# A change to a kernel

A Trainium2 kernel in raw Bass. Each change is traced through the code before it is run; then its result is given, and at the end why.

## The inputs

From the reference program:

~~~python
kernel_name = 'mk_adaln_ffn_d1_seqx_r8_30df48'
_drawn_inputs = setup_inputs
def setup_inputs(seed: int=0):
    np.random.seed(seed)
    _w = jnp.asarray
    def _rec_inputs():
        import jax
        import jax.numpy as jnp
        _rk = jax.random.key(seed)
        x = -7.109e-05 + 0.9999 * jax.random.normal(jax.random.fold_in(_rk, 1), (8, 128, 512), jnp.float32)
        _lenS = 128 - jax.random.randint(jax.random.fold_in(_rk, 7), (8,), 0, max(1, 128 // 4) + 1, jnp.int32)
        _lenS2 = 128 - jax.random.randint(jax.random.fold_in(_rk, 8), (8,), 0, max(1, 128 // 4) + 1, jnp.int32)
        itok_B_0_15 = jax.random.randint(jax.random.fold_in(_rk, 11), (8,), 0, 16, jnp.int32)
        return (x, itok_B_0_15)
    x, itok_B_0_15 = _rec_inputs()
    def _L0_cond_setup():
        import jax, jax.numpy as jnp
        import numpy as np
        SCALING = 16.0 / 16
        key = jax.random.key(seed)
        k1, k2, k3, k4, k5 = jax.random.split(key, 5)
        B, S, D_IN, D_OUT, R, N_ADPT = (8, 256, 512, 512, 16, 16)
        x = jax.random.normal(k1, (B, S, D_IN), dtype=jnp.float32)
        adapter_indices = jax.random.randint(k2, (B,), 0, N_ADPT, dtype=jnp.int32)
        W = jax.random.normal(k3, (D_IN, D_OUT), dtype=jnp.float32) * 0.02
        lora_A = jax.random.normal(k4, (N_ADPT, D_IN, R), dtype=jnp.float32) * 0.02
        lora_B = jax.random.normal(k5, (N_ADPT, R, D_OUT), dtype=jnp.float32) * 0.02
        return {'x': x, 'adapter_indices': adapter_indices, 'W': W, 'lora_A': lora_A, 'lora_B': lora_B}
    _L0_cond_all = _L0_cond_setup()
    _L0_cond_in = {k: v for k, v in _L0_cond_all.items() if k in ('W', 'lora_A', 'lora_B')}
    del _L0_cond_all
    def _L0_ffn_setup():
        import jax, jax.numpy as jnp
        import numpy as np
        BATCH, TOK, DIM, OUT = (4, 256, 512, 512)
        E, R, TOP_K = (8, 16, 2)
        SCALING = 16.0 / R
        key = jax.random.key(seed)
        ks = jax.random.split(key, 6)
        return {'x': jax.random.normal(ks[0], (BATCH, TOK, DIM), dtype=jnp.float32), 'W_base': jax.random.normal(ks[1], (OUT, DIM), dtype=jnp.float32) / np.sqrt(DIM), 'b_base': jax.random.normal(ks[2], (OUT,), dtype=jnp.float32) * 0.01, 'W_gate': jax.random.normal(ks[3], (E, DIM), dtype=jnp.float32) * 0.01, 'A': jax.random.normal(ks[4], (E, R, DIM), dtype=jnp.float32) / np.sqrt(DIM), 'B': jax.random.normal(ks[5], (OUT, OUT // OUT * R * 0 + R), dtype=jnp.float32)[None].repeat(E, 0) * 0.0 + jax.random.normal(ks[5], (E, OUT, R), dtype=jnp.float32) * 0.02}
    _L0_ffn_all = _L0_ffn_setup()
    _L0_ffn_in = {k: v for k, v in _L0_ffn_all.items() if k in ('W_base', 'b_base', 'W_gate', 'A', 'B')}
    del _L0_ffn_all
    return {'x': x, 'itok_B_0_15': itok_B_0_15, 'L0_cond_W': _L0_cond_in['W'], 'L0_cond_lora_A': _L0_cond_in['lora_A'], 'L0_cond_lora_B': _L0_cond_in['lora_B'], 'L0_ffn_W_base': _L0_ffn_in['W_base'], 'L0_ffn_b_base': _L0_ffn_in['b_base'], 'L0_ffn_W_gate': _L0_ffn_in['W_gate'], 'L0_ffn_A': _L0_ffn_in['A'], 'L0_ffn_B': _L0_ffn_in['B']}
def setup_inputs(seed=0):
    import zlib
    import numpy as np
    out = dict(_drawn_inputs(seed))
    spreads = {}
    factors = {'L0_ffn_b_base': 6.242, 'L0_ffn_W_gate': 7.537}
    for name, (base, spread) in spreads.items():
        noise = np.random.default_rng([zlib.crc32(name.encode()), seed]).standard_normal(out[name].shape)
        drawn = base * np.exp(spread * noise) if base else spread * noise
        out[name] = jnp.asarray(drawn.astype(out[name].dtype))
    for name, factor in factors.items():
        out[name] = (out[name] * factor).astype(out[name].dtype)
    return out
~~~

## The kernel

This version passes the check below.

~~~python
from contextlib import ExitStack
import concourse.bass as bass
from concourse import mybir
F32 = mybir.dt.float32
F32R = mybir.dt.float32r
U32 = mybir.dt.uint32
ALU = mybir.AluOpType
ACT = mybir.ActivationFunctionType
P = 128
NT = 8
D = 512
KC = D // P
R = 16
NA = 16
E = 8
ER = E * R
GH = E + ER
WIDE = GH + D
HALF = D // 2
LEFT = GH + HALF
OWN = R + LEFT
TOP = 2
PAIRS = NT // 2
Q = 64
ONES = 3 * R
ROWS = ONES + 2
COLS = Q + ROWS
FIRST = D - P
WARM_UPS = 24
X_EARLY = 4
DMA = 16
def adaln_ffn_kernel(nc, x_t, itok, fold_in, lora, ffn_b, bias, out):
    ctx = ExitStack()
    with ctx:
        def sb(name, shape, dt=F32):
            return ctx.enter_context(nc.sbuf_tensor(name, shape, dt))
        def sem(name):
            return ctx.enter_context(nc.semaphore(name))
        w_raw = sb("w_raw", [P, KC, D + WIDE])
        lora_raw = sb("lora_raw", [P, NT, 2 * KC * R])
        x_raw = sb("x_raw", [P, NT, KC, P])
        ffn_b_raw = sb("ffn_b_raw", [P, D])
        bias_raw = sb("bias_raw", [1, D])
        wt_hi = sb("wt_hi", [P, KC, D], F32R)
        wt_lo = sb("wt_lo", [P, KC, D], F32R)
        wg_hi = sb("wg_hi", [P, KC, WIDE], F32R)
        wg_lo = sb("wg_lo", [P, KC, WIDE], F32R)
        lb_hi = sb("lb_hi", [P, KC, 2, PAIRS, R], F32R)
        lb_lo = sb("lb_lo", [P, KC, 2, PAIRS, R], F32R)
        x_hi = sb("x_hi", [P, NT, KC, P], F32R)
        x_lo = sb("x_lo", [P, NT, KC, P], F32R)
        ffn_b_hi = sb("ffn_b_hi", [P, D], F32R)
        ffn_b_lo = sb("ffn_b_lo", [P, D], F32R)
        bias_hi = sb("bias_hi", [1, D], F32R)
        bias_lo = sb("bias_lo", [1, D], F32R)
        cl_hi = sb("cl_hi", [P, KC, OWN + R], F32R)
        cl_lo = sb("cl_lo", [P, KC, OWN + R], F32R)
        cr_hi = sb("cr_hi", [P, KC, HALF], F32R)
        cr_lo = sb("cr_lo", [P, KC, HALF], F32R)
        bw_hi = sb("bw_hi", [P, WIDE], F32R)
        bw_lo = sb("bw_lo", [P, WIDE], F32R)
        bw_rows = sb("bw_rows", [P, 2, PAIRS, WIDE], F32R)
        xa_rows = sb("xa_rows", [P, 2, P])
        xa_t = sb("xa_t", [P, 2, P], F32R)
        top_val = sb("top_val", [P, 2, 8])
        top_idx = sb("top_idx", [P, 2, 8], U32)
        top_diff = sb("top_diff", [P, 2, TOP])
        top_exp = sb("top_exp", [P, 2, TOP])
        top_sum = sb("top_sum", [P, 2, 1])
        top_rcp = sb("top_rcp", [P, 2, 1])
        onehot = sb("onehot", [P, 2, TOP, E])
        weighted = sb("weighted", [P, 2, TOP, E])
        route = sb("route", [P, 2, E])
        hw = sb("hw", [P, 2, ER])
        hw_hi = sb("hw_hi", [P, 2, P], F32R)
        hw_lo = sb("hw_lo", [P, 2, P], F32R)
        y_out = sb("y_out", [P, NT, D])
        table_warm = sb("table_warm", [P, 1])
        ident = sb("ident", [P, P])
        expert_id = sb("expert_id", [P, E])
        bank = [ctx.enter_context(nc.psum_tensor(f"bank{i}", [P, 512], F32)) for i in range(8)]
        left_bank = bank[0:3] + bank[7:8]
        right_bank = bank[4:6]
        t1_bank, t2_bank = bank[3], bank[6]
        bwl_bank, bwr_bank = bank[6], bank[7]
        w_first_loaded = sem("w_first_loaded")
        wa_loaded = [sem(f"wa_loaded{m}") for m in range(KC)]
        wb_loaded = [sem(f"wb_loaded{m}") for m in range(KC)]
        x_loaded = [sem(f"x_loaded{t}") for t in range(NT)]
        lora_loaded, ffn_b_loaded, bias_loaded = sem("lora_loaded"), sem("ffn_b_loaded"), sem("bias_loaded")
        ident_zero, ident_ready, const_ready = (
            sem("ident_zero"), sem("ident_ready"), sem("const_ready"))
        w_hi_done, w_lo_done = sem("w_hi_done"), sem("w_lo_done")
        gh0_hi_done, gh0_lo_done = sem("gh0_hi_done"), sem("gh0_lo_done")
        lb_hi_done, lb_lo_done = sem("lb_hi_done"), sem("lb_lo_done")
        x_hi_done, x_lo_done = sem("x_hi_done"), sem("x_lo_done")
        ffn_b_hi_done, ffn_b_lo_done = sem("ffn_b_hi_done"), sem("ffn_b_lo_done")
        bias_hi_done, bias_lo_done = sem("bias_hi_done"), sem("bias_lo_done")
        cl_summed, cl_plus_i, cl_hi_done, cl_lo_done = sem("cl_summed"), sem("cl_plus_i"), sem("cl_hi_done"), sem("cl_lo_done")
        cr_summed, cr_plus_i, cr_hi_done, cr_lo_done = sem("cr_summed"), sem("cr_plus_i"), sem("cr_hi_done"), sem("cr_lo_done")
        bw_summed, bw_hi_done, bw_lo_done = sem("bw_summed"), sem("bw_hi_done"), sem("bw_lo_done")
        last_right_copied = sem("last_right_copied")
        even_zeros, odd_zeros = sem("even_zeros"), sem("odd_zeros")
        bw_loaded = [sem(f"bw_loaded{q}") for q in range(PAIRS)]
        bias_rows_loaded = sem("bias_rows_loaded")
        la_hi_done, la_lo_done = sem("la_hi_done"), sem("la_lo_done")
        left_done, xa_hi_done, xa_done, t1_done, xa_t_done = (
            sem("left_done"), sem("xa_hi_done"), sem("xa_done"), sem("t1_done"), sem("xa_t_done"))
        lg_done, lz_done, gate_step, diff_done, exp_done, hw_done = (
            sem("lg_done"), sem("lz_done"), sem("gate_step"), sem("diff_done"), sem("exp_done"), sem("hw_done"))
        t2_done, hw_hi_done, hw_lo_done = sem("t2_done"), sem("hw_hi_done"), sem("hw_lo_done")
        zl_done, zr_done, yl_done, yr_done, out_stored = (
            sem("zl_done"), sem("zr_done"), sem("yl_done"), sem("yr_done"), sem("out_stored"))
        def raw_wt(m):
            return w_raw[:, m, 0:D]
        def raw_gh(m):
            return w_raw[:, m, D:D + GH]
        def wg_cols(m):
            return slice(GH, WIDE) if m == 0 else slice(0, WIDE)
        def raw_wg(m):
            return w_raw[:, m, D:][:, wg_cols(m)]
        def lb(t, h):
            return t[:, :, h]
        def raw_lb(h):
            return lora_raw[:, :, KC * R:].rearrange("p (q h) (c r) -> p h c q r", h=2, c=KC)[:, h]
        def raw_la(t):
            return lora_raw[:, t, 0:KC * R].rearrange("p (c r) -> p c r", c=KC)
        def own_cols(t):
            return slice(0, OWN) if t % 2 == 0 else slice(R, R + OWN)
        def a_cols(t):
            return slice(0, R) if t % 2 == 0 else slice(OWN, OWN + R)
        def left(t):
            return left_bank[t % 4]
        def right(t):
            return right_bank[t % 2][:, 0:HALF]
        def fold_right(i):
            return bank[4 + i // 2][:, i % 2 * HALF:(i % 2 + 1) * HALF]
        GATE = slice(R, R + E)
        H = slice(R + E, R + GH)
        OUT_LEFT = slice(R + GH, OWN)
        LORA_LEFT = slice(R, OWN)
        block = ctx.enter_context(nc.Block())
        @block.sync
        def _(sp):
            sp.dma_start(w_raw[:, 0, FIRST:D + GH], fold_in[0, :, FIRST:D + GH]).then_inc(w_first_loaded, DMA)
            sp.dma_start(w_raw[:, 0, 0:FIRST], fold_in[0, :, 0:FIRST]).then_inc(wa_loaded[0], DMA)
            sp.dma_start(w_raw[:, 0, D + GH:], fold_in[0, :, D + GH:]).then_inc(wb_loaded[0], DMA)
            for m in range(1, KC):
                sp.dma_start(w_raw[:, m, 0:D + GH], fold_in[m, :, 0:D + GH]).then_inc(wa_loaded[m], DMA)
                sp.dma_start(w_raw[:, m, D + GH:], fold_in[m, :, D + GH:]).then_inc(wb_loaded[m], DMA)
            def load_x(t):
                sp.dma_start(x_raw[:, t], x_t[t]).then_inc(x_loaded[t], DMA)
            load_x(0)
            load_x(1)
            sp.dma_start(ffn_b_raw[:], ffn_b).then_inc(ffn_b_loaded, DMA)
            sp.dma_start(bias_raw[:], bias).then_inc(bias_loaded, DMA)
            sp.wait_ge(lora_loaded, NT * DMA)
            for t in range(2, NT):
                load_x(t)
            def spread(part, n, q, loaded):
                for h in range(2):
                    sp.dma_start(bw_rows[h * Q + n * R:h * Q + (n + 1) * R, h, q, :].bitcast(F32),
                                 part[h * Q + q * R:h * Q + (q + 1) * R, :].bitcast(F32)).then_inc(loaded, DMA)
            sp.wait_ge(even_zeros, 1)
            sp.wait_ge(odd_zeros, 1)
            sp.wait_ge(bw_hi_done, 2)
            spread(bw_hi, 0, 0, bw_loaded[0])
            spread(bw_hi, 2, 0, bw_loaded[0])
            sp.wait_ge(bw_lo_done, 2)
            spread(bw_lo, 1, 0, bw_loaded[0])
            for q in range(1, PAIRS):
                spread(bw_hi, 0, q, bw_loaded[q])
                spread(bw_hi, 2, q, bw_loaded[q])
                spread(bw_lo, 1, q, bw_loaded[q])
            for t in range(NT - 1):
                sp.wait_ge(yl_done, t + 1)
                sp.wait_ge(yr_done, t + 1)
                sp.dma_start(out[t], y_out[:, t]).then_inc(out_stored, DMA)
            sp.wait_ge(last_right_copied, 1)
            sp.dma_start(out[NT - 1, :, HALF:], y_out[:, NT - 1, HALF:]).then_inc(out_stored, DMA)
            sp.wait_ge(out_stored, (NT + 1) * DMA)
        @block.gpsimd
        def _(pool):
            _, adapters = nc.values_load_multi_w_load_instructions(
                itok[0:1, :], engines=[mybir.EngineType.Pool], min_val=0, max_val=NA - 1)
            for b in range(NT):
                pool.dma_start(lora_raw[:, b, :], lora[bass.ds(adapters[b], 1), :, :].rearrange("a p c -> (a p) c")).then_inc(lora_loaded, DMA)
            nc.gpsimd.memset(ident[:], 0.0).then_inc(ident_zero, 1)
            pool.wait_ge(ident_zero, 1)
            nc.gpsimd.affine_select(out=ident[:], in_=ident[:], compare_op=ALU.not_equal, fill=1.0, base=0,
                                    pattern=[[-1, P]], channel_multiplier=1).then_inc(ident_ready, 1)
            nc.gpsimd.iota(expert_id[:], pattern=[[1, E]], base=0, channel_multiplier=0,
                           allow_small_or_imprecise_dtypes=True).then_inc(const_ready, 1)
            nc.gpsimd.memset(xa_rows[:], 0.0).then_inc(const_ready, 1)
            pool.wait_ge(const_ready, 2)
            for h in range(2):
                nc.gpsimd.memset(xa_rows[:, :, h * Q + ONES:h * Q + ROWS], 1.0).then_inc(const_ready, 1)
            pool.wait_ge(const_ready, 4)
            nc.gpsimd.memset(bw_rows[:, 1].bitcast(F32), 0.0).then_inc(odd_zeros, 1)
            pool.wait_ge(odd_zeros, 1)
            pool.wait_ge(even_zeros, 1)
            pool.wait_ge(bias_loaded, DMA)
            nc.gpsimd.tensor_copy(bias_hi[:], bias_raw[:]).then_inc(bias_hi_done, 1)
            pool.wait_ge(bias_hi_done, 1)
            nc.gpsimd.tensor_tensor(bias_lo[:], bias_raw[:], bias_hi[:].bitcast(F32), ALU.subtract).then_inc(bias_lo_done, 1)
            pool.wait_ge(bias_lo_done, 1)
            for h in range(2):
                for n, part in enumerate((bias_hi, bias_lo)):
                    row = h * Q + ONES + n
                    pool.dma_start(bw_rows[row:row + 1, h, :, GH:].bitcast(F32),
                                   part[:].bitcast(F32).unsqueeze(1).broadcast_to([1, PAIRS, D])).then_inc(bias_rows_loaded, DMA)
            pool.wait_ge(lora_loaded, NT * DMA)
            for t in range(NT):
                if t >= 2:
                    pool.wait_ge(left_done, t - 1)
                nc.gpsimd.tensor_copy(cl_hi[:, :, a_cols(t)], raw_la(t)).then_inc(la_hi_done, 1)
                pool.wait_ge(la_hi_done, t + 1)
                nc.gpsimd.tensor_tensor(cl_lo[:, :, a_cols(t)], raw_la(t), cl_hi[:, :, a_cols(t)].bitcast(F32),
                                        ALU.subtract).then_inc(la_lo_done, 1)
                pool.wait_ge(la_lo_done, t + 1)
        @block.scalar
        def _(act):
            nc.scalar.activation(table_warm[:], nc.const_aps.tensor(0.0, [P, 1], F32), ACT.Exp)
            act.wait_ge(w_first_loaded, DMA)
            for m in range(KC):
                act.wait_ge(wa_loaded[m], DMA)
                nc.scalar.copy(wt_hi[:, m, :], raw_wt(m)).then_inc(w_hi_done, 1)
                act.wait_ge(wb_loaded[m], DMA)
                nc.scalar.copy(wg_hi[:, m, wg_cols(m)], raw_wg(m)).then_inc(w_hi_done, 1)
            nc.scalar.copy(wg_hi[:, 0, 0:GH], raw_gh(0)).then_inc(gh0_hi_done, 1)
            def split_x(t):
                act.wait_ge(x_loaded[t], DMA)
                nc.scalar.copy(x_hi[:, t], x_raw[:, t]).then_inc(x_hi_done, 1)
            split_x(0)
            split_x(1)
            act.wait_ge(lora_loaded, NT * DMA)
            for h in range(2):
                nc.scalar.copy(lb(lb_hi, h), raw_lb(h)).then_inc(lb_hi_done, 1)
            act.wait_ge(ffn_b_loaded, DMA)
            nc.scalar.copy(ffn_b_hi[:], ffn_b_raw[:]).then_inc(ffn_b_hi_done, 1)
            for i in range(KC):
                act.wait_ge(cl_summed, i + 1)
                if i < 2:
                    act.wait_ge(cl_plus_i, i + 1)
                nc.scalar.copy(cl_hi[:, i, LORA_LEFT], bank[i][:, 0:LEFT]).then_inc(cl_hi_done, 1)
            for n in range(2):
                act.wait_ge(cr_summed, n + 1)
                if n == 1:
                    act.wait_ge(cr_plus_i, 1)
                nc.scalar.copy(cr_hi[:, 2 * n:2 * n + 2, :].rearrange("p c n -> p (c n)"), bank[4 + n][:]).then_inc(cr_hi_done, 1)
            split_x(2)
            act.wait_ge(bw_summed, 1)
            nc.scalar.copy(bw_hi[:, 0:LEFT], bwl_bank[:, 0:LEFT]).then_inc(bw_hi_done, 1)
            nc.scalar.copy(bw_hi[:, LEFT:], bwr_bank[:, 0:HALF]).then_inc(bw_hi_done, 1)
            split_x(3)
            def copy_xa_t(q):
                act.wait_ge(t1_done, q + 1)
                if q >= 2:
                    act.wait_ge(lz_done, q - 1)
                nc.scalar.copy(xa_t[0:COLS, q % 2, :], t1_bank[0:COLS, 0:P]).then_inc(xa_t_done, 1)
            def exp_top(t):
                act.wait_ge(diff_done, t + 1)
                nc.scalar.activation(top_exp[:, t % 2], top_diff[:, t % 2], ACT.Exp,
                                     accum_out=top_sum[:, t % 2]).then_inc(exp_done, 1)
            def split_hw(t):
                act.wait_ge(t2_done, t + 1)
                if t >= 2:
                    act.wait_ge(zr_done, t - 1)
                nc.scalar.copy(hw_hi[:, t % 2, :], t2_bank[:, 0:P]).then_inc(hw_hi_done, 1)
            def copy_left(t):
                act.wait_ge(zl_done, t + 1)
                nc.scalar.copy(y_out[:, t, 0:HALF], left(t)[:, OUT_LEFT]).then_inc(yl_done, 1)
            def copy_right(t):
                act.wait_ge(zr_done, t + 1)
                nc.scalar.copy(y_out[:, t, HALF:], right(t)).then_inc(yr_done, 1)
            for q in range(PAIRS):
                t = 2 * q
                copy_xa_t(q)
                if q >= 1:
                    copy_left(t - 2)
                exp_top(t)
                if q >= 1:
                    copy_right(t - 2)
                    copy_left(t - 1)
                    copy_right(t - 1)
                exp_top(t + 1)
                if t + X_EARLY < NT:
                    split_x(t + X_EARLY)
                split_hw(t)
                if t + X_EARLY < NT:
                    split_x(t + X_EARLY + 1)
                split_hw(t + 1)
            copy_left(NT - 2)
            copy_right(NT - 2)
            copy_left(NT - 1)
            act.wait_ge(yl_done, NT)
            act.dma_start(out[NT - 1, :, 0:HALF], y_out[:, NT - 1, 0:HALF]).then_inc(out_stored, DMA)
        @block.vector
        def _(dve):
            nc.vector.memset(bw_rows[:, 0].bitcast(F32), 0.0).then_inc(even_zeros, 1)
            def lo(out, raw, hi, done):
                nc.vector.tensor_tensor(out, raw, hi.bitcast(F32), ALU.subtract).then_inc(done, 1)
            for m in range(KC):
                dve.wait_ge(w_hi_done, 2 * m + 1)
                lo(wt_lo[:, m, :], raw_wt(m), wt_hi[:, m, :], w_lo_done)
                dve.wait_ge(w_hi_done, 2 * m + 2)
                lo(wg_lo[:, m, wg_cols(m)], raw_wg(m), wg_hi[:, m, wg_cols(m)], w_lo_done)
            dve.wait_ge(gh0_hi_done, 1)
            lo(wg_lo[:, 0, 0:GH], raw_gh(0), wg_hi[:, 0, 0:GH], gh0_lo_done)
            def split_x(t):
                dve.wait_ge(x_hi_done, t + 1)
                lo(x_lo[:, t], x_raw[:, t], x_hi[:, t], x_lo_done)
            split_x(0)
            split_x(1)
            for h in range(2):
                dve.wait_ge(lb_hi_done, h + 1)
                lo(lb(lb_lo, h), raw_lb(h), lb(lb_hi, h), lb_lo_done)
            dve.wait_ge(ffn_b_hi_done, 1)
            lo(ffn_b_lo[:], ffn_b_raw[:], ffn_b_hi[:], ffn_b_lo_done)
            def split_left(i):
                dve.wait_ge(cl_hi_done, i + 1)
                lo(cl_lo[:, i, LORA_LEFT], bank[i][:, 0:LEFT], cl_hi[:, i, LORA_LEFT], cl_lo_done)
            def split_right(n):
                dve.wait_ge(cr_hi_done, n + 1)
                lo(cr_lo[:, 2 * n:2 * n + 2, :].rearrange("p c n -> p (c n)"), bank[4 + n][:],
                   cr_hi[:, 2 * n:2 * n + 2, :].rearrange("p c n -> p (c n)"), cr_lo_done)
            dve.wait_ge(ident_ready, 1)
            for i in range(2):
                dve.wait_ge(cl_summed, i + 1)
                diag = bank[i][:, GH + i * P:GH + (i + 1) * P]
                nc.vector.tensor_tensor(diag, diag, ident[:], ALU.add).then_inc(cl_plus_i, 1)
            for i in range(KC):
                split_left(i)
            dve.wait_ge(cr_summed, 2)
            for n in range(2):
                diag = bank[5][:, n * (HALF + P):n * (HALF + P) + P]
                add = nc.vector.tensor_tensor(diag, diag, ident[:], ALU.add)
            add.then_inc(cr_plus_i, 1)
            for n in range(2):
                split_right(n)
            split_x(2)
            dve.wait_ge(bw_hi_done, 1)
            lo(bw_lo[:, 0:LEFT], bwl_bank[:, 0:LEFT], bw_hi[:, 0:LEFT], bw_lo_done)
            dve.wait_ge(bw_hi_done, 2)
            lo(bw_lo[:, LEFT:], bwr_bank[:, 0:HALF], bw_hi[:, LEFT:], bw_lo_done)
            split_x(3)
            steps = [0]
            def step(instruction):
                instruction.then_inc(gate_step, 1)
                steps[0] += 1
                dve.wait_ge(gate_step, steps[0])
            def split_xa(t):
                q = t // 2
                dve.wait_ge(left_done, t + 1)
                if q >= 2:
                    dve.wait_ge(t1_done, q - 1)
                xa = left(t)[:, a_cols(t)].unsqueeze(1).broadcast_to([P, 2, R])
                at = t % 2 * Q
                rows = xa_rows[:, q % 2, at:at + ONES].rearrange("p (n r) -> p n r", n=3)
                nc.vector.tensor_copy(rows[:, 0:2, :].bitcast(F32R), xa).then_inc(xa_hi_done, 1)
                dve.wait_ge(xa_hi_done, t + 1)
                nc.vector.tensor_tensor(rows[:, 2, :].bitcast(F32R), xa[:, 0, :], rows[:, 0, :], ALU.subtract).then_inc(xa_done, 1)
            def split_hw(t):
                dve.wait_ge(hw_hi_done, t + 1)
                if t >= 2:
                    dve.wait_ge(zr_done, t - 1)
                lo(hw_lo[:, t % 2, :], t2_bank[:, 0:P], hw_hi[:, t % 2, :], hw_lo_done)
            def gate(t):
                n = t % 2
                logits = left(t)[:, GATE]
                h = left(t)[:, H].rearrange("p (e r) -> p e r", e=E)
                dve.wait_ge(lg_done, t // 2 + 1)
                step(nc.vector.max(top_val[:, n], logits))
                nc.vector.tensor_scalar(top_diff[:, n], top_val[:, n, 0:TOP], top_val[:, n, 0:1], None,
                                        ALU.subtract).then_inc(diff_done, 1)
                step(nc.vector.max_index(top_idx[:, n], top_val[:, n], logits))
                step(nc.vector.tensor_tensor(onehot[:, n], expert_id[:].unsqueeze(1).broadcast_to([P, TOP, E]),
                                             top_idx[:, n, 0:TOP].unsqueeze(2).broadcast_to([P, TOP, E]), ALU.is_equal))
                dve.wait_ge(exp_done, t + 1)
                nc.vector.reciprocal(top_rcp[:, n], top_sum[:, n])
                step(nc.vector.tensor_tensor(weighted[:, n], onehot[:, n],
                                             top_exp[:, n].unsqueeze(2).broadcast_to([P, TOP, E]), ALU.mult))
                step(nc.vector.tensor_tensor(route[:, n], weighted[:, n, 0, :], weighted[:, n, 1, :], ALU.add))
                if t >= 2:
                    dve.wait_ge(t2_done, t - 1)
                nc.vector.scalar_tensor_tensor(out=hw[:, n].rearrange("p (e r) -> p e r", e=E), in0=h,
                                               scalar=top_rcp[:, n], in1=route[:, n].unsqueeze(2).broadcast_to([P, E, R]),
                                               op0=ALU.mult, op1=ALU.mult).then_inc(hw_done, 1)
            dve.wait_ge(const_ready, 4)
            split_xa(0)
            split_xa(1)
            for t in range(0, NT, 2):
                gate(t)
                gate(t + 1)
                if t + 2 < NT:
                    split_xa(t + 2)
                split_hw(t)
                if t + X_EARLY < NT:
                    split_x(t + X_EARLY)
                if t + 2 < NT:
                    split_xa(t + 3)
                split_hw(t + 1)
                if t + X_EARLY < NT:
                    split_x(t + X_EARLY + 1)
            dve.wait_ge(zr_done, NT)
            nc.vector.tensor_copy(y_out[:, NT - 1, HALF:], right(NT - 1)).then_inc(last_right_copied, 1)
        @block.tensor
        def _(pe):
            def product(out, a_hi, a_lo, b_hi, b_lo, first, last):
                nc.tensor.matmul(out, a_hi, b_hi, start=first, stop=False, skip_group_check=True)
                nc.tensor.matmul(out, a_hi, b_lo, start=False, stop=False, skip_group_check=True)
                return nc.tensor.matmul(out, a_lo, b_hi, start=False, stop=last, skip_group_check=True)
            def fold_pass(m, w, wg):
                cols = slice(GH, LEFT) if m == 0 else slice(0, LEFT)
                for i in range(KC):
                    rows = slice(i * P, (i + 1) * P)
                    nc.tensor.matmul(bank[i][:, cols], w[:, m, rows], wg[:, m, cols],
                                     start=False, stop=False, skip_group_check=True)
                    nc.tensor.matmul(fold_right(i), w[:, m, rows], wg[:, m, LEFT:],
                                     start=(m == 0 and w is wt_hi and wg is wg_hi and i % 2 == 0), stop=False, skip_group_check=True)
            def Left(t, chunks):
                pe.wait_ge(x_lo_done, t + 1)
                pe.wait_ge(la_lo_done, t + 1)
                if t >= 4:
                    pe.wait_ge(yl_done, t - 3)
                for c in chunks:
                    if t == 0:
                        pe.wait_ge(cl_lo_done, c + 1)
                    mm = product(left(t)[:, own_cols(t)], x_hi[:, t, c, :], x_lo[:, t, c, :],
                                 cl_hi[:, c, own_cols(t)], cl_lo[:, c, own_cols(t)], c == 0, False)
                if chunks[-1] == KC - 1:
                    mm.then_inc(left_done, 1)
            def Right(t, chunks):
                if t >= 2 and chunks[0] == 0:
                    pe.wait_ge(yr_done, t - 1)
                for c in chunks:
                    if t == 0:
                        pe.wait_ge(cr_lo_done, c // 2 + 1)
                    product(right(t), x_hi[:, t, c, :], x_lo[:, t, c, :], cr_hi[:, c, :], cr_lo[:, c, :], c == 0, False)
            def T1(q):
                pe.wait_ge(xa_done, 2 * q + 2)
                if q == 0:
                    pe.wait_ge(ident_ready, 1)
                    pe.wait_ge(const_ready, 4)
                if q >= 1:
                    pe.wait_ge(xa_t_done, q)
                nc.tensor.transpose(t1_bank[0:COLS, 0:P], xa_rows[:, q % 2, 0:COLS], ident[:]).then_inc(t1_done, 1)
            def Lora_left(q):
                pe.wait_ge(xa_t_done, q + 1)
                if q == 0:
                    pe.wait_ge(even_zeros, 1)
                    pe.wait_ge(odd_zeros, 1)
                    pe.wait_ge(bias_rows_loaded, 4 * DMA)
                pe.wait_ge(bw_loaded[q], 6 * DMA)
                for t in (2 * q, 2 * q + 1):
                    mm = nc.tensor.matmul(left(t)[:, LORA_LEFT], xa_t[0:COLS, q % 2, :], bw_rows[0:COLS, t % 2, q, 0:LEFT],
                                          start=False, stop=False, skip_group_check=True)
                mm.then_inc(lg_done, 1)
            def Lora_right(q):
                for t in (2 * q, 2 * q + 1):
                    mm = nc.tensor.matmul(right(t), xa_t[0:COLS, q % 2, :], bw_rows[0:COLS, t % 2, q, LEFT:],
                                          start=False, stop=False, skip_group_check=True)
                mm.then_inc(lz_done, 1)
            def T2(t):
                pe.wait_ge(hw_done, t + 1)
                if t == 0:
                    pe.wait_ge(bw_lo_done, 2)
                if t >= 1:
                    pe.wait_ge(hw_lo_done, t)
                nc.tensor.transpose(t2_bank[:, 0:P], hw[:, t % 2, :], ident[:]).then_inc(t2_done, 1)
            def Delta(t):
                if t == 0:
                    pe.wait_ge(ffn_b_lo_done, 1)
                pe.wait_ge(hw_lo_done, t + 1)
                product(left(t)[:, OUT_LEFT], hw_hi[:, t % 2, :], hw_lo[:, t % 2, :], ffn_b_hi[:, 0:HALF], ffn_b_lo[:, 0:HALF],
                        False, True).then_inc(zl_done, 1)
                product(right(t), hw_hi[:, t % 2, :], hw_lo[:, t % 2, :], ffn_b_hi[:, HALF:], ffn_b_lo[:, HALF:],
                        False, True).then_inc(zr_done, 1)
            def Last_delta():
                t = NT - 1
                halves = ((left(t)[:, OUT_LEFT], slice(0, HALF), zl_done), (right(t), slice(HALF, D), zr_done))
                pe.wait_ge(hw_hi_done, t + 1)
                for z, cols, _ in halves:
                    nc.tensor.matmul(z, hw_hi[:, t % 2, :], ffn_b_hi[:, cols], start=False, stop=False, skip_group_check=True)
                    nc.tensor.matmul(z, hw_hi[:, t % 2, :], ffn_b_lo[:, cols], start=False, stop=False, skip_group_check=True)
                pe.wait_ge(hw_lo_done, t + 1)
                for z, cols, done in halves:
                    nc.tensor.matmul(z, hw_lo[:, t % 2, :], ffn_b_hi[:, cols], start=False, stop=True, skip_group_check=True).then_inc(done, 1)
            ones = nc.const_aps.tensor(1.0, [P, P], mybir.dt.bfloat16)
            for _ in range(WARM_UPS):
                nc.tensor.matmul(bwr_bank[:, 0:P], ones, ones, start=True, stop=True)
            pe.wait_ge(w_first_loaded, DMA)
            for i in (3, 0, 1, 2):
                if i == 0:
                    pe.wait_ge(wa_loaded[0], DMA)
                nc.tensor.matmul(bank[i][:, 0:GH], w_raw[:, 0, i * P:(i + 1) * P], raw_gh(0),
                                 start=True, stop=False, skip_group_check=True)
            for m in range(KC - 1):
                pe.wait_ge(w_hi_done, 2 * m + 2)
                fold_pass(m, wt_hi, wg_hi)
                pe.wait_ge(w_lo_done, 2 * m + 1)
                fold_pass(m, wt_lo, wg_hi)
                pe.wait_ge(w_lo_done, 2 * m + 2)
                fold_pass(m, wt_hi, wg_lo)
            m = KC - 1
            pe.wait_ge(w_lo_done, 2 * KC)
            for i in range(KC):
                rows = slice(i * P, (i + 1) * P)
                product(bank[i][:, 0:LEFT], wt_hi[:, m, rows], wt_lo[:, m, rows], wg_hi[:, m, 0:LEFT], wg_lo[:, m, 0:LEFT],
                        False, True).then_inc(cl_summed, 1)
            for i in range(KC):
                rows = slice(i * P, (i + 1) * P)
                mm = product(fold_right(i), wt_hi[:, m, rows], wt_lo[:, m, rows], wg_hi[:, m, LEFT:], wg_lo[:, m, LEFT:],
                             False, True)
                if i % 2 == 1:
                    mm.then_inc(cr_summed, 1)
            pe.wait_ge(lb_lo_done, 2)
            pe.wait_ge(gh0_lo_done, 1)
            for m in range(KC):
                b_hi, b_lo = lb_hi[:, m].rearrange("p h q r -> p (h q r)"), lb_lo[:, m].rearrange("p h q r -> p (h q r)")
                product(bwl_bank[:, 0:LEFT], b_hi, b_lo, wg_hi[:, m, 0:LEFT], wg_lo[:, m, 0:LEFT], m == 0, m == KC - 1)
                mm = product(bwr_bank[:, 0:HALF], b_hi, b_lo, wg_hi[:, m, LEFT:], wg_lo[:, m, LEFT:], m == 0, m == KC - 1)
            mm.then_inc(bw_summed, 1)
            ALL = (0, 1, 2, 3)
            Left(0, ALL)
            Left(1, ALL)
            Right(0, ALL)
            T1(0)
            Right(1, ALL)
            Lora_left(0)
            Lora_right(0)
            Left(2, ALL)
            T2(0)
            Left(3, ALL)
            T2(1)
            Delta(0)
            T1(1)
            Delta(1)
            Lora_left(1)
            Left(4, ALL)
            T2(2)
            Left(5, ALL)
            T2(3)
            for q in range(2, PAIRS):
                t = 2 * q
                Right(t - 2, ALL)
                T1(q)
                Right(t - 1, ALL)
                Lora_left(q)
                Lora_right(q - 1)
                Delta(t - 2)
                Delta(t - 1)
                if t + 2 < NT:
                    Left(t + 2, ALL)
                    T2(t)
                    Left(t + 3, ALL)
                    T2(t + 1)
            t = NT - 2
            Right(t, ALL)
            T2(t)
            Right(t + 1, (0, 1))
            T2(t + 1)
            Right(t + 1, (2, 3))
            Lora_right(PAIRS - 1)
            Delta(t)
            Last_delta()
def kernel(x, itok_B_0_15, L0_cond_W, L0_cond_lora_A, L0_cond_lora_B, L0_ffn_W_base, L0_ffn_b_base,
           L0_ffn_W_gate, L0_ffn_A, L0_ffn_B):
    import numpy as np
    import concourse.bacc as bacc
    from concourse.bass_utils import run_bass_kernel_spmd
    a = np.asarray
    def chunked(w):
        return a(w).reshape(KC, P, -1)
    fold_in = np.concatenate([chunked(a(L0_cond_W).T), chunked(a(L0_ffn_W_gate).T),
                              chunked(a(L0_ffn_A).reshape(ER, D).T), chunked(a(L0_ffn_W_base).T)], axis=2)
    lora_a = a(L0_cond_lora_A).reshape(NA, KC, P, R).transpose(0, 2, 1, 3).reshape(NA, P, KC * R)
    lora_b = a(L0_cond_lora_B).transpose(0, 2, 1).reshape(NA, KC, P, R).transpose(0, 2, 1, 3).reshape(NA, P, KC * R)
    arrays = {
        "x_t": a(x).reshape(NT, P, KC, P).transpose(0, 3, 2, 1),
        "itok": a(itok_B_0_15).reshape(1, NT),
        "fold_in": fold_in,
        "lora": np.concatenate([lora_a, lora_b], axis=2),
        "ffn_b": a(L0_ffn_B).transpose(0, 2, 1).reshape(ER, D),
        "bias": a(L0_ffn_b_base).reshape(1, D),
    }
    arrays = {name: np.ascontiguousarray(v) for name, v in arrays.items()}
    nc = bacc.Bacc("TRN2", target_bir_lowering=False, num_devices=1)
    args = [nc.dram_tensor(name, v.shape, mybir.dt.from_np(v.dtype), kind="ExternalInput").ap()
            for name, v in arrays.items()]
    out = nc.dram_tensor("out", (NT, P, D), F32, kind="ExternalOutput").ap()
    adaln_ffn_kernel(nc, *args, out)
    result = run_bass_kernel_spmd(nc, [arrays], core_ids=[0])
    return result.results[0]["out"]
~~~

## The check

Each version is built for the chip and then run in the instruction-level simulator with its race detector on. The run must end, and the outputs must be finite and agree with the reference within bounds. A version can fail by a data race, a semaphore race, a deadlock, NaN or inf, wrong values, a read of memory that it has not written, or a refusal by the build. The simulator fills memory that was never written with NaN and refuses most reads of bytes that still belong to an earlier tile. The race detector takes semaphore waits and drains, with what follows from them, as order. Queue order serves between TensorE's matmuls and transposes, except in the row-tile case below; on another engine it does not order a compute instruction's write after an earlier compute instruction's read, whatever the distance. It also counts as data races, when nothing orders them, two engines on one PSUM bank and 32-partition quadrant, reads included; two matmuls from different row tiles of one tiling mode into one bank and quadrant; and two Pool instructions in which different Q7 cores both read or both write the same 16 partitions, the cores being counted from each operand's start partition. A wait on an engine's compute instruction covers its earlier compute instructions. Most reads of SBUF or PSUM bytes last written under another tensor's name are refused, padding included.

## Change 1, to the kernel above

~~~diff
--- before.py
+++ after.py
@@ -99,7 +99,7 @@
         cl_summed, cl_plus_i, cl_hi_done, cl_lo_done = sem("cl_summed"), sem("cl_plus_i"), sem("cl_hi_done"), sem("cl_lo_done")
         cr_summed, cr_plus_i, cr_hi_done, cr_lo_done = sem("cr_summed"), sem("cr_plus_i"), sem("cr_hi_done"), sem("cr_lo_done")
         bw_summed, bw_hi_done, bw_lo_done = sem("bw_summed"), sem("bw_hi_done"), sem("bw_lo_done")
-        last_right_copied = sem("last_right_copied")
+        last_left_copied = sem("last_left_copied")
         even_zeros, odd_zeros = sem("even_zeros"), sem("odd_zeros")
         bw_loaded = [sem(f"bw_loaded{q}") for q in range(PAIRS)]
         bias_rows_loaded = sem("bias_rows_loaded")
@@ -176,8 +176,8 @@
                 sp.wait_ge(yl_done, t + 1)
                 sp.wait_ge(yr_done, t + 1)
                 sp.dma_start(out[t], y_out[:, t]).then_inc(out_stored, DMA)
-            sp.wait_ge(last_right_copied, 1)
-            sp.dma_start(out[NT - 1, :, HALF:], y_out[:, NT - 1, HALF:]).then_inc(out_stored, DMA)
+            sp.wait_ge(last_left_copied, 1)
+            sp.dma_start(out[NT - 1, :, 0:HALF], y_out[:, NT - 1, 0:HALF]).then_inc(out_stored, DMA)
             sp.wait_ge(out_stored, (NT + 1) * DMA)
         @block.gpsimd
         def _(pool):
@@ -292,9 +292,9 @@
                 split_hw(t + 1)
             copy_left(NT - 2)
             copy_right(NT - 2)
-            copy_left(NT - 1)
-            act.wait_ge(yl_done, NT)
-            act.dma_start(out[NT - 1, :, 0:HALF], y_out[:, NT - 1, 0:HALF]).then_inc(out_stored, DMA)
+            copy_right(NT - 1)
+            act.wait_ge(yr_done, NT)
+            act.dma_start(out[NT - 1, :, HALF:], y_out[:, NT - 1, HALF:]).then_inc(out_stored, DMA)
         @block.vector
         def _(dve):
             nc.vector.memset(bw_rows[:, 0].bitcast(F32), 0.0).then_inc(even_zeros, 1)
@@ -402,8 +402,8 @@
                 split_hw(t + 1)
                 if t + X_EARLY < NT:
                     split_x(t + X_EARLY + 1)
-            dve.wait_ge(zr_done, NT)
-            nc.vector.tensor_copy(y_out[:, NT - 1, HALF:], right(NT - 1)).then_inc(last_right_copied, 1)
+            dve.wait_ge(zl_done, NT)
+            nc.vector.tensor_copy(y_out[:, NT - 1, 0:HALF], left(NT - 1)[:, OUT_LEFT]).then_inc(last_left_copied, 1)
         @block.tensor
         def _(pe):
             def product(out, a_hi, a_lo, b_hi, b_lo, first, last):
@@ -456,8 +456,8 @@
                     mm = nc.tensor.matmul(left(t)[:, LORA_LEFT], xa_t[0:COLS, q % 2, :], bw_rows[0:COLS, t % 2, q, 0:LEFT],
                                           start=False, stop=False, skip_group_check=True)
                 mm.then_inc(lg_done, 1)
-            def Lora_right(q):
-                for t in (2 * q, 2 * q + 1):
+            def Lora_right(q, tiles):
+                for t in tiles:
                     mm = nc.tensor.matmul(right(t), xa_t[0:COLS, q % 2, :], bw_rows[0:COLS, t % 2, q, LEFT:],
                                           start=False, stop=False, skip_group_check=True)
                 mm.then_inc(lz_done, 1)
@@ -476,16 +476,6 @@
                         False, True).then_inc(zl_done, 1)
                 product(right(t), hw_hi[:, t % 2, :], hw_lo[:, t % 2, :], ffn_b_hi[:, HALF:], ffn_b_lo[:, HALF:],
                         False, True).then_inc(zr_done, 1)
-            def Last_delta():
-                t = NT - 1
-                halves = ((left(t)[:, OUT_LEFT], slice(0, HALF), zl_done), (right(t), slice(HALF, D), zr_done))
-                pe.wait_ge(hw_hi_done, t + 1)
-                for z, cols, _ in halves:
-                    nc.tensor.matmul(z, hw_hi[:, t % 2, :], ffn_b_hi[:, cols], start=False, stop=False, skip_group_check=True)
-                    nc.tensor.matmul(z, hw_hi[:, t % 2, :], ffn_b_lo[:, cols], start=False, stop=False, skip_group_check=True)
-                pe.wait_ge(hw_lo_done, t + 1)
-                for z, cols, done in halves:
-                    nc.tensor.matmul(z, hw_lo[:, t % 2, :], ffn_b_hi[:, cols], start=False, stop=True, skip_group_check=True).then_inc(done, 1)
             ones = nc.const_aps.tensor(1.0, [P, P], mybir.dt.bfloat16)
             for _ in range(WARM_UPS):
                 nc.tensor.matmul(bwr_bank[:, 0:P], ones, ones, start=True, stop=True)
@@ -528,7 +518,7 @@
             T1(0)
             Right(1, ALL)
             Lora_left(0)
-            Lora_right(0)
+            Lora_right(0, (0, 1))
             Left(2, ALL)
             T2(0)
             Left(3, ALL)
@@ -547,7 +537,7 @@
                 T1(q)
                 Right(t - 1, ALL)
                 Lora_left(q)
-                Lora_right(q - 1)
+                Lora_right(q - 1, (t - 2, t - 1))
                 Delta(t - 2)
                 Delta(t - 1)
                 if t + 2 < NT:
@@ -559,11 +549,12 @@
             Right(t, ALL)
             T2(t)
             Right(t + 1, (0, 1))
+            Lora_right(PAIRS - 1, (t,))
             T2(t + 1)
+            Delta(t)
             Right(t + 1, (2, 3))
-            Lora_right(PAIRS - 1)
-            Delta(t)
-            Last_delta()
+            Lora_right(PAIRS - 1, (t + 1,))
+            Delta(t + 1)
 def kernel(x, itok_B_0_15, L0_cond_W, L0_cond_lora_A, L0_cond_lora_B, L0_ffn_W_base, L0_ffn_b_base,
            L0_ffn_W_gate, L0_ffn_A, L0_ffn_B):
     import numpy as np
~~~

### Trace

1. The diff, hunk by hunk.
- Hunk 1 renames `last_right_copied` to `last_left_copied`.
- Hunk 2 (SP): waits on `last_left_copied`, stores `out[7, :, 0:256]`; touches `out_stored`.
- Hunk 3 (ACT): `copy_right(7)` replaces `copy_left(7)`; waits `yr_done` 8; stores `out[7, :, 256:]`.
- Hunk 4 (DVE): waits `zl_done` 8, copies `left(7)[:, OUT_LEFT]` to `y_out[:, 7, 0:256]`.
- Hunk 5: `Lora_right` takes `tiles`; one `lz_done` increment per call.
- Hunk 6 removes `Last_delta` with its waits on `hw_hi_done` 8 and `hw_lo_done` 8.
- Hunks 7 and 8 pass `(0, 1)` and `(t - 2, t - 1)`.
- Hunk 9 reorders the TensorE tail; touches banks 2, 4, 5, 6, 7 and `lz_done`, `zl_done`, `zr_done`.

2. Banks. `left_bank` is banks 0, 1, 2, 7, so left(6) is bank 2 and left(7) bank 7. right(6) is bank 4, right(7) bank 5, `t2_bank` bank 6. With R = 16, GH = 136, LEFT = 392, OWN = 408, `OUT_LEFT` is 152:408, 256 columns, matching `0:HALF`. The new DVE copy has one fp32 PSUM input and an SBUF output, which VectorE may do.

3. Hunks 7 and 8. Old calls covered `(2q, 2q+1)`: q = 0 gives (0, 1); loop q = 2 has t = 4 and gives (2, 3); loop q = 3 has t = 6 and gives (4, 5). The tiles are unchanged.

4. New TensorE tail, t = 6: Right(6, ALL), T2(6), Right(7, (0,1)), Lora_right(3, (6,)), T2(7), Delta(6), Right(7, (2,3)), Lora_right(3, (7,)), Delta(7). Does each sum get all its terms? Bank 4: Right(6) opens with `c == 0` as start, then the LoRA matmul, then Delta(6). Bank 5: Right(7) chunk 0 starts, chunks 1 to 3, LoRA, Delta(7). The Trainium skill, page "PSUM — Partial Sum Buffer", states that a starting matmul clears the bits only of its own bank. The matmuls and the transpose placed between chunks 1 and 2 go to banks 4, 6 and 2, so bank 5 keeps its bits. Delta(7) issues `product(...)` with hi·hi, hi·lo and lo·hi, the three terms of `Last_delta`. Each sum is complete.

5. `lz_done`. It now counts four calls before... by hand: (0,1), (2,3), (4,5), (6,), (7,), so 5 instead of 4. The only wait is `act.wait_ge(lz_done, q - 1)` for q = 2, 3, values 1 and 2. Increments 1 and 2 are the same matmuls as before. Increments 4 and 5 follow `Lora_left(3)`, whose `pe.wait_ge(xa_t_done, 4)` puts them after ACT has passed both waits. No wait can be met by a different increment.

6. Reads of Lora_right(3, ·): `xa_t[0:COLS, 1, :]` and `bw_rows[0:COLS, t % 2, 3, LEFT:]`. `Lora_left(3)` has waited `xa_t_done` 4 and `bw_loaded[3]` 96 earlier in the queue. No later `copy_xa_t` exists, so slot 1 is never rewritten.

7. Removed waits. Delta(7) has `pe.wait_ge(hw_lo_done, 8)`. DVE `split_hw(7)` waits `hw_hi_done` 8 before the `lo` that raises `hw_lo_done` to 8, so the write of `hw_hi[:, 1]` is covered too.

8. Can the tail lock? Delta(6) needs `hw_lo_done` 7, as T2(7) does just before it. DVE `split_hw(6)` needs `hw_hi_done` 7 and `zr_done` 5. ACT `split_hw(6)` needs `t2_done` 7 from T2(6) and `exp_top(7)`, which needs only `lg_done` 4 through `gate(7)`. Delta(7) needs `split_hw(7)` on both engines: `t2_done` 8 and `zr_done` 6, both raised earlier in the TensorE queue. `Right(7, (2,3))` waits on nothing, since `chunks[0]` is 2. ACT `copy_left(6)` and `copy_right(6)` need 7 from Delta(6); `copy_right(7)` needs `zr_done` 8 from Delta(7). No cycle forms.

9. Counts. `yr_done`: the ACT loop gives tiles 0 to 5, then `copy_right(6)` makes 7 and `copy_right(7)` makes 8, meeting `act.wait_ge(yr_done, NT)`. `yl_done` now ends at 7. Its waits: SP at most 7, and `Left(t)` at most `t - 3` = 4. `zl_done` and `zr_done` reach 8 through Delta(0) to Delta(7). `out_stored`: 7 full tiles plus two halves is 9 × 16 = 144, equal to `(NT + 1) * DMA`.

10. Bank 7, the new DVE read. The question is whether another engine touches bank 7 at the same time; the same PSUM page counts any two engines on one bank and quadrant, reads included. TensorE: the last write to bank 7 is the left `product` of Delta(7), whose final matmul carries `.then_inc(zl_done, 1)`; `dve.wait_ge(zl_done, NT)` covers it and all earlier TensorE work. The matmuls after it write `right(7)`, bank 5. ACT: its last read of bank 7 is `copy_left(3)`, which raises `yl_done` to 4; `Left(7)` waits `yl_done` 4, so that read precedes the chain to `zl_done` 8. ACT no longer reads left(7). Do DVE's own reads in `gate(7)` end before Delta(7) writes? T2(7) waits `hw_done` 8, raised by the last instruction of `gate(7)`, and T2(7) precedes Delta(7).

11. Bank 5, the new ACT read. `act.wait_ge(zr_done, 8)` is met by the last TensorE instruction. DVE last read bank 5 in `split_right(1)`, ordered by `cr_lo_done` 2 at Right(0) chunk 2. The DVE read of `right(7)` is gone. Right(7) chunk 0 still waits `yr_done` 6 for `copy_right(5)`.

12. Delta(6) moved earlier: who now runs beside the later matmuls? Bank 2: `gate(6)` ends with `hw_done` 7, waited by T2(6) before Delta(6). After Delta(6), ACT reads banks 2 and 4 while TensorE writes only banks 5 and 7. The LoRA matmul into bank 4 precedes the `zr_done` 7 increment, and the Trainium skill, page "TensorE: Matmul & The Clock Gate", states that matmuls complete in program order. Bank 6: T2(7) waits `hw_lo_done` 7, and the ACT and DVE reads of tile 7 are ordered by `hw_hi_done` 8. All tail operands start at partition 0, with 128 or COLS = 114 rows, so no second row tile appears.

13. Neighbours and stores. The DVE copy follows `split_hw(7)`, which touches bank 6, `hw_hi` and `hw_lo`; no bytes are shared. `y_out[:, 7, 0:256]` has one writer, DVE, and SP reads it after `last_left_copied` 1. `y_out[:, 7, 256:]` has one writer, ACT, and the ACT DMA follows `yr_done` 8. The two DMAs write disjoint halves of `out[7]` and together cover all 512 columns.

14. Weighing. No step reached a fault: the counts agree, the tail has no wait cycle, and the sums keep their terms. The riskiest new access is the DVE read of bank 7 while TensorE still runs the right half of Delta(7). It is closed by `dve.wait_ge(zl_done, NT)`, with the remaining matmuls going to bank 5. The forecast is that this version passes.

Verdict before the run: it passes the check (chance of passing: 93 in 100).

### Result

The version passed the check. It also gave the right result on a Trainium2 chip.

## Why change 1 passed

A near version failed with a data race:

~~~text
PsumBankConflict: PSUM bank conflict (core 0): Activation READ(bank5) and the earlier DVE READ(bank5) both use PSUM bank 5, partitions 0-31, and nothing orders them: the earlier instruction is DVE instruction #122 and engine Activation is only synchronized with DVE instructions through #121.
Prior Instruction I-699 : DVE TensorCopy wait:S[zr_done]>=8 out=[dt.float32@y_out_set+3840:[[4096, 128], [1, 128]]] in=[dt.float32@bank5_set:[[512, 128], [1, 128]]]  update:S[last_right_copied]++1
Current Instruction I-443 : ACT TensorCopy wait:S[zr_done]>=8 out=[dt.float32@y_out_set+3968:[[4096, 128], [1, 128]]] in=[dt.float32@bank5_set+128:[[512, 128], [1, 128]]]  update:S[yr_done]++1
~~~

From that version to this one:

~~~diff
--- before.py
+++ after.py
@@ -100,5 +100,5 @@
         cr_summed, cr_plus_i, cr_hi_done, cr_lo_done = sem("cr_summed"), sem("cr_plus_i"), sem("cr_hi_done"), sem("cr_lo_done")
         bw_summed, bw_hi_done, bw_lo_done = sem("bw_summed"), sem("bw_hi_done"), sem("bw_lo_done")
-        last_right_copied = sem("last_right_copied")
+        last_left_copied = sem("last_left_copied")
         even_zeros, odd_zeros = sem("even_zeros"), sem("odd_zeros")
         bw_loaded = [sem(f"bw_loaded{q}") for q in range(PAIRS)]
@@ -177,7 +177,6 @@
                 sp.wait_ge(yr_done, t + 1)
                 sp.dma_start(out[t], y_out[:, t]).then_inc(out_stored, DMA)
-            sp.wait_ge(last_right_copied, 1)
-            sp.wait_ge(yr_done, NT)
-            sp.dma_start(out[NT - 1, :, HALF:], y_out[:, NT - 1, HALF:]).then_inc(out_stored, DMA)
+            sp.wait_ge(last_left_copied, 1)
+            sp.dma_start(out[NT - 1, :, 0:HALF], y_out[:, NT - 1, 0:HALF]).then_inc(out_stored, DMA)
             sp.wait_ge(out_stored, (NT + 1) * DMA)
         @block.gpsimd
@@ -294,9 +293,7 @@
             copy_left(NT - 2)
             copy_right(NT - 2)
-            copy_left(NT - 1)
-            act.wait_ge(zr_done, NT)
-            nc.scalar.copy(y_out[:, NT - 1, HALF + P:], right(NT - 1)[:, P:]).then_inc(yr_done, 1)
-            act.wait_ge(yl_done, NT)
-            act.dma_start(out[NT - 1, :, 0:HALF], y_out[:, NT - 1, 0:HALF]).then_inc(out_stored, DMA)
+            copy_right(NT - 1)
+            act.wait_ge(yr_done, NT)
+            act.dma_start(out[NT - 1, :, HALF:], y_out[:, NT - 1, HALF:]).then_inc(out_stored, DMA)
         @block.vector
         def _(dve):
@@ -406,6 +403,6 @@
                 if t + X_EARLY < NT:
                     split_x(t + X_EARLY + 1)
-            dve.wait_ge(zr_done, NT)
-            nc.vector.tensor_copy(y_out[:, NT - 1, HALF:HALF + P], right(NT - 1)[:, 0:P]).then_inc(last_right_copied, 1)
+            dve.wait_ge(zl_done, NT)
+            nc.vector.tensor_copy(y_out[:, NT - 1, 0:HALF], left(NT - 1)[:, OUT_LEFT]).then_inc(last_left_copied, 1)
         @block.tensor
         def _(pe):
~~~

The tightest place is the drain of tile 7, where ACT and DVE read PSUM with no semaphore between them. The version holds because they read different banks. DVE reads `left(NT - 1)[:, OUT_LEFT]` in bank 7 after `dve.wait_ge(zl_done, NT)`, while the remaining matmuls write bank 5. ACT's `copy_right(NT - 1)` reads bank 5 after `zr_done` 8, the last matmul.

The near version split bank 5 between the two engines. I-699 is DVE's copy of `right(NT - 1)[:, 0:P]` to `y_out` offset 3840 (7 × 512 + 256). I-443 is ACT's copy of `right(NT - 1)[:, P:]` to offset 3968. Both wait on `zr_done` 8 and neither waits on the other.

The deciding rule comes from the message and from the Trainium skill, page "PSUM — Partial Sum Buffer", and the two agree: two engines must not use one bank and quadrant at once, even when both read and the columns are disjoint. That page reports an error and wrong read data on trn2; no chip run of the near version is shown.

The original kernel also had `dve.wait_ge(zr_done, NT)` before a DVE read of bank 5. ACT then read bank 7, and its last bank 5 read, `copy_right(5)`, was ordered by `pe.wait_ge(yr_done, t - 1)` at 6.

The trace in hindsight. Steps 10 and 11 decided it: each bank of tile 7 has one reading engine at the end, behind a wait on its last matmul. Step 11's "The DVE read of `right(7)` is gone" closes the fault of the near version, though step 14 ranked DVE against TensorE as the riskiest pair.

Step 8 is false in "needs only `lg_done` 4": `exp_top(7)` also stands behind `copy_right(5)`, which waits `zr_done` 6, and `gate(7)` behind `gate(6)`, which waits `exp_done` 7 and `t2_done` 5. The TensorE increments among these come from T2(4) and Delta(5), ahead of the tail, so no cycle forms.

No step rested on left-out lines or a guess.

To carry over. When the final PSUM evacuation is shared between ScalarE and VectorE, list the bank and quadrant that each copy reads. Two copies released by the same TensorE semaphore need different banks or quadrants, or a wait between them; different columns of one bank are not enough.
